# A change to a kernel

A Trainium2 kernel in Tile. Each change is traced through the code before it is run; then its result is given, and at the end why.

## The inputs

From the reference program:

~~~python
kernel_name = 'mk_conv_attn_hybrid_d2_conv_nchw384_bd3b13'
~~~

The reference program's inputs, by name, type and shape:

~~~text
x: float32 [8, 384, 32, 32]
L0_conv_norm_w: float32 [384]
L0_conv_in_proj_w: float32 [768, 384]
L0_conv_conv1d_w: float32 [384, 4]
L0_conv_conv1d_b: float32 [384]
L0_conv_x_proj_w: float32 [56, 384]
L0_conv_dt_proj_w: float32 [384, 24]
L0_conv_dt_proj_b: float32 [384]
L0_conv_A_log: float32 [384, 16]
L0_conv_D_param: float32 [384]
L0_conv_out_proj_w: float32 [384, 384]
L0_conv_scale_mod: float32 [1]
L0_conv_dw_w: float32 [384, 3, 3]
L0_conv_dw_b: float32 [384]
L0_conv_res_scale: float32 [1]
L1_attn_Wq: float32 [384, 384]
L1_attn_bq: float32 [384]
L1_attn_Wk: float32 [384, 384]
L1_attn_bk: float32 [384]
L1_attn_Wv: float32 [384, 384]
L1_attn_bv: float32 [384]
L1_attn_Wo: float32 [384, 384]
L1_attn_bo: float32 [384]
L1_ffn_c_fc_1: float32 [1536, 32]
L1_ffn_c_fc_2: float32 [1, 12]
L1_ffn_c_proj_1: float32 [32, 1536]
L1_ffn_c_proj_2: float32 [12, 1]
~~~

## The kernel

This version passes the check below. Parts that the changes do not touch are left out, as marked.

~~~python
from contextlib import ExitStack
import concourse.bass as bass
import concourse.tile as tile
from concourse import mybir
from concourse._compat import with_exitstack
from concourse.masks import make_causal_mask, make_identity
F32 = mybir.dt.float32
BF16 = mybir.dt.bfloat16
AF = mybir.ActivationFunctionType
ALU = mybir.AluOpType
AX = mybir.AxisListType
PSUM = bass.MemoryType.PSUM
DRAM = bass.MemoryType.DRAM
P = 128
B, C, H, W = 8, 384, 32, 32
L = H * W
CT = C // P
HALF = 512
NH = L // HALF
RH = HALF // W
NS = 16
# ... lines 22 to 27 stand in the diff
FT = FF // P
KI, KO = 32, 12
RG = P // KI
COLS = {}
_n = 0
for _name, _w in (
    ("norm_w", 1), ("conv1d_b", 1), ("dt_b", 1), ("D", 1), ("dw_b", 1),
    ("bq", 1), ("bk", 1), ("bo", 1), ("fc2", 1),
    ("conv1d_w", 4), ("dw_w", 9), ("A_log", NS),
):
    COLS[_name] = (_n, _w)
    _n += _w
NCOL = _n
@with_exitstack
def conv_attn_hybrid_kernel(
    ctx: ExitStack,
    tc: tile.TileContext,
    x: bass.AP,
    chan: bass.AP,
    in_wT: bass.AP,
    xp_wT: bass.AP,
    dt_wT: bass.AP,
    out_wT: bass.AP,
    scale_mod: bass.AP,
    res_scale: bass.AP,
    Wq: bass.AP,
    Wk: bass.AP,
    Wv: bass.AP,
    bv: bass.AP,
    Wo: bass.AP,
    fc1T: bass.AP,
    proj1T: bass.AP,
    proj2: bass.AP,
    out: bass.AP,
):
    nc = tc.nc
    const = ctx.enter_context(tc.tile_pool(name="const", bufs=1))
    dram = ctx.enter_context(tc.tile_pool(name="dram", bufs=1, space=DRAM))
    ident = const.tile([P, P], F32, name="ident")
    make_identity(nc, ident)
    ones = const.tile([P, P], F32, name="ones")
    nc.gpsimd.memset(ones, 1.0)
    eps6 = const.tile([P, 1], F32, name="eps6")
    nc.gpsimd.memset(eps6, 1e-6)
    eps5 = const.tile([P, 1], F32, name="eps5")
    nc.gpsimd.memset(eps5, 1e-5)
    cv = const.tile([P, CT, NCOL], F32, name="cv")
    nc.sync.dma_start(cv, chan.rearrange("(c p) k -> p c k", p=P))
    def col(name, c, k=0):
        i = COLS[name][0] + k
        return cv[:, c, i : i + 1]
    x1d = [dram.tile([C, L], F32, name=f"x1d_{b}", tag=f"x1d_{b}") for b in range(B)]
    def mm(out_, lhsT, rhs, first, last):
        nc.tensor.matmul(out_, lhsT=lhsT, rhs=rhs, start=first, stop=last)
    def rsqrt_mean(dst, ssum, eps):
        nc.scalar.activation(dst, ssum, AF.Ln, bias=eps, scale=1.0 / C)
# ... lines 84 to 95 stand in the diff
        w_xp = w0.tile([P, CT, P], F32, name="w_xp")
        nc.gpsimd.memset(w_xp, 0.0)
        xp_w = xp_wT.rearrange("(c p) e -> p c e", p=P)
        for c in range(CT):
            nc.sync.dma_start(w_xp[:, :, c * KI : c * KI + RANK], xp_w[:, :, 0:RANK])
        nc.sync.dma_start(w_xp[:, :, CT * KI : P], xp_w[:, :, RANK:XD])
        w_dt = w0.tile([P, P], F32, name="w_dt")
        for c in range(CT):
            nc.sync.dma_start(w_dt[c * KI : c * KI + RANK, :], dt_wT[:, c * P : (c + 1) * P])
        w_out = w0.tile([P, CT, C], F32, name="w_out")
        nc.sync.dma_start(w_out, out_wT.rearrange("(c p) e -> p c e", p=P))
        res = w0.tile([P, 1], F32, name="res")
        nc.sync.dma_start(res, res_scale.partition_broadcast(P))
        rsm = w0.tile([P, 1], F32, name="rsm")
        nc.sync.dma_start(rsm, scale_mod.partition_broadcast(P))
# ... lines 111 to 116 stand in the diff
            for j in range(GJ):
                nc.sync.dma_start(
                    nA[e * NS : (e + 1) * NS, :].rearrange("n (a j) -> n a j", j=GJ)[:, :, j],
                    chan.rearrange("(a e j) k -> e j k a", e=GC, j=GJ)[e, j, a0 : a0 + NS, :],
# ... lines 121 to 134 stand in the diff
        nc.gpsimd.memset(one, 1.0)
        for base, sign in ((0, 1), (NS - 1, -1)):
            nc.gpsimd.affine_select(
                one, one, pattern=[[-sign * NS, GC]], compare_op=ALU.is_ge, fill=0.0, base=base,
                channel_multiplier=sign,
# ... lines 140 to 416 stand in the diff
    sm = ctx.enter_context(tc.tile_pool(name="sm", bufs=6))
    psp_ = ctx.enter_context(tc.tile_pool(name="psp", bufs=3, space=PSUM))
    psc_ = ctx.enter_context(tc.tile_pool(name="psc", bufs=2, space=PSUM))
    wts = {}
    for name, src in (("q", Wq), ("k", Wk), ("v", Wv), ("o", Wo)):
        wts[name] = w1.tile([P, CT, C], F32, name=f"w_{name}")
        nc.sync.dma_start(wts[name], src.rearrange("(c p) e -> p c e", p=P))
    bvb = w1.tile([P, C], F32, name="bvb")
    nc.sync.dma_start(bvb, bv.partition_broadcast(P))
    w_fc1 = w1.tile([P, FT // RG, P], F32, name="w_fc1")
    for r in range(RG):
        nc.sync.dma_start(
            w_fc1[r * KI : (r + 1) * KI], fc1T.rearrange("i (a r e) -> r i a e", r=RG, e=P)[r]
        )
    w_p1 = w1.tile([P, FT, KI], F32, name="w_p1")
    nc.sync.dma_start(w_p1, proj1T.rearrange("(f p) i -> p f i", p=P))
    neg = w1.tile([P, P], F32, name="neg")
    make_causal_mask(nc, neg, mask_val=-1e30)
    kr1 = w1.tile([P, CT, RG, KI], F32, name="kr1")
    for c in range(CT):
        nc.vector.tensor_scalar_mul(kr1[:, c], ones.rearrange("p (r i) -> p r i", i=KI), col("fc2", c))
        for base, sign in ((c * P, 1), (KO - 1 - c * P, -1)):
            nc.gpsimd.affine_select(
                kr1[:, c], kr1[:, c], pattern=[[0, RG], [-sign * KO, KI]], compare_op=ALU.is_ge, fill=0.0,
                base=base, channel_multiplier=sign,
            )
    kr2 = w1.tile([P, C], F32, name="kr2")
    nc.sync.dma_start(kr2, proj2.partition_broadcast(P))
    for r in range(RG):
        k2 = kr2[r * KI : (r + 1) * KI]
        for base, sign in ((0, 1), (KO - 1, -1)):
            nc.gpsimd.affine_select(
                k2, k2, pattern=[[sign, C]], compare_op=ALU.is_ge, fill=0.0, base=base,
                channel_multiplier=-sign * KO,
            )
    def pair(name):
        return psp_.tile([P, 2, HALF], F32, tag="s", name=name)
    def wide(name):
        return pair(name).rearrange("p a t -> p (a t)")
    def halves():
        return [slice(hf * HALF, (hf + 1) * HALF) for hf in range(NH)]
    def layernorm(dst, src, n):
        pm = wide(f"pm_{n}")
        for hs in halves():
            for c in range(CT):
                mm(pm[:, hs], ones, src[:, c, hs], c == 0, c == CT - 1)
        for c in range(CT):
            nc.vector.scalar_tensor_tensor(dst[:, c, :], pm, -1.0 / C, src[:, c, :], ALU.mult, ALU.add)
        pv = wide(f"pv_{n}")
        sqs = []
        for c in range(CT):
            sq = att.tile([P, L], F32, tag="w4k", name=f"lsq_{n}_{c}", bufs=5)
            nc.scalar.activation(sq, dst[:, c, :], AF.Square)
            sqs.append(sq)
        for hs in halves():
            for c in range(CT):
                mm(pv[:, hs], ones, sqs[c][:, hs], c == 0, c == CT - 1)
        rs = att.tile([P, L], F32, tag="w4k", name=f"lrs_{n}", bufs=5)
        rsqrt_mean(rs, pv, eps5)
        for c in range(CT):
            nc.gpsimd.tensor_mul(dst[:, c, :], dst[:, c, :], rs)
    def start(b):
        x1 = tok.tile([P, CT, L], F32, tag="x1", name=f"x1_{b}")
        nc.sync.dma_start(x1, x1d[b].rearrange("(c p) t -> p c t", p=P))
        xn = tok.tile([P, CT, L], F32, tag="xn", name=f"xn_{b}")
        layernorm(xn, x1, f"a{b}")
        qT = tok.tile([P, CT, L], F32, tag="qT", name=f"qT_{b}", bufs=1)
        kT = tok.tile([P, CT, L], F32, tag="kT", name=f"kT_{b}", bufs=1)
        v = tok.tile([P, L // P, C], F32, tag="v", name=f"v_{b}", bufs=1)
        for m in range(CT):
            for w, dst in (("q", qT), ("k", kT)):
                pq = wide(f"p{w}_{b}_{m}")
                for hs in halves():
                    for c in range(CT):
                        mm(pq[:, hs], wts[w][:, c, m * P : (m + 1) * P], xn[:, c, hs], c == 0, c == CT - 1)
                if w == "q":
                    nc.vector.tensor_scalar(
                        dst[:, m, :], pq, col("bq", m), HD**-0.5, ALU.add, ALU.mult
                    )
                else:
                    nc.scalar.activation(dst[:, m, :], pq, AF.Identity, bias=col("bk", m))
        for t in range(L // P):
            pv = psc_.tile([P, HALF], F32, tag="c", name=f"pvv_{b}_{t}")
            for c in range(CT):
                mm(pv[:, 0:C], xn[:, c, t * P : (t + 1) * P], wts["v"][:, c, :], c == 0, c == CT - 1)
            nc.vector.tensor_add(v[:, t, :], pv[:, 0:C], bvb)
        return x1, qT, kT, v
    def attend(b, hp, hf, qT, kT, v, cT):
        pc = psc_.tile([P, HALF], F32, tag="c", name=f"pc_{b}_{hp}_{hf}")
        nq = HALF // P
        n = f"{b}_{hp}_{hf}"
        top, bottom = slice(0, HD), slice(HD, P)
        pT = att.tile([P, 2, (hf + 1) * nq, nq, P], F32, tag=f"pT{hf}", name=f"pT_{n}", bufs=1)
        for qi in range(nq):
            i = hf * nq + qi
            nk = (i + 1) * P
            segs = [(k0, min(nk, k0 + HALF)) for k0 in range(0, nk, HALF)]
            ss = []
            nmax = sm.tile([P, 2, 2], F32, tag="nmax", name=f"nmax_{n}_{qi}")
            for g, (k0, k1) in enumerate(segs):
                s = pair(f"s_{n}_{qi}_{g}")
                ss.append(s)
                diag = k1 == nk
                for hh, r in enumerate((top, bottom)):
                    mm(s[:, hh, 0 : k1 - k0], qT[r, hp, i * P : nk], kT[r, hp, k0:k1], True, not diag)
                if diag:
                    for hh in range(2):
                        mm(s[:, hh, i * P - k0 : k1 - k0], ident, neg, False, True)
                nc.vector.tensor_reduce(nmax[:, g, :], s[:, :, 0 : k1 - k0], AX.X, ALU.max, negate=True)
# ... lines 526 to 528 left out
            p = att.tile([P, 2, L], F32, tag="w8k", name=f"p_{n}_{qi}", bufs=2)
            for hh in range(2):
                for g, (k0, k1) in enumerate(segs):
                    nc.scalar.activation(
                        p[:, hh, k0:k1], ss[g][:, hh, 0 : k1 - k0], AF.Exp, bias=nmax[:, 0, hh : hh + 1],
# ... lines 534 to 538 left out
            for hh in range(2):
                nc.gpsimd.tensor_scalar(
                    p[:, hh, 0:nk], p[:, hh, 0:nk], den[:, 0, hh : hh + 1], 1.0, ALU.mult, ALU.mult
                )
                for j0 in range(0, i + 1, 4):
                    j1 = min(i + 1, j0 + 4)
                    t = psc_.tile([P, 4, P], F32, tag="c", name=f"t_{n}_{hh}_{qi}_{j0}")
                    for j in range(j0, j1):
                        nc.tensor.transpose(t[:, j - j0, :], p[:, hh, j * P : (j + 1) * P], ident)
                    if j0 == 0:
                        nc.vector.tensor_copy(pT[:, hh, j0:j1, qi, :], t[:, 0 : j1 - j0, :])
                    else:
                        nc.scalar.copy(pT[:, hh, j0:j1, qi, :], t[:, 0 : j1 - j0, :])
        nj = (hf + 1) * nq
        for j in range(nj):
            q0 = max(0, j - hf * nq)
            for hh, r in enumerate((top, bottom)):
                head = 2 * hp + hh
                mm(
                    pc[r, q0 * P : HALF],
# ... lines 559 to 563 left out
        nc.scalar.copy(cT[:, hp, hf * HALF : (hf + 1) * HALF], pc)
    def project(b, x1, cT):
        for m in range(CT):
            po = wide(f"po_{b}_{m}")
            for hs in halves():
                for c in range(CT):
                    mm(po[:, hs], wts["o"][:, c, m * P : (m + 1) * P], cT[:, c, hs], c == 0, c == CT - 1)
            nc.vector.scalar_tensor_tensor(x1[:, m, :], po, col("bo", m), x1[:, m, :], ALU.add, ALU.add)
    def feed_forward(b, x1):
        xn = tok.tile([P, CT, L], F32, tag="xn", name=f"xn2_{b}")
        layernorm(xn, x1, f"f{b}")
        y = att.tile([P, L], F32, tag="y", name=f"y_{b}", bufs=1)
        py = wide(f"pyf_{b}")
        for hs in halves():
            for c in range(CT):
                mm(py[:, hs], kr1[:, c].rearrange("p r i -> p (r i)"), xn[:, c, hs], c == 0, c == CT - 1)
        nc.vector.tensor_copy(y, py)
        z = att.tile([P, L], F32, tag="y2", name=f"zf_{b}", bufs=1)
        for hf, hs in enumerate(halves()):
            pz = psc_.tile([P, HALF], F32, tag="c", name=f"pzf_{b}_{hf}")
            for a in range(FT // RG):
                for r0 in range(0, RG, 2):
                    ph = pair(f"ph_{b}_{hf}_{a}_{r0}")
                    for r in (r0, r0 + 1):
                        rows_ = slice(r * KI, (r + 1) * KI)
                        mm(ph[:, r - r0, :], w_fc1[rows_, a, :], y[rows_, hs], True, True)
                    g = att.tile([P, 2, HALF], F32, tag="w4k", name=f"g_{b}_{hf}_{a}_{r0}", bufs=5)
                    nc.scalar.activation(g, ph, AF.Gelu)
                    for r in (r0, r0 + 1):
                        mm(
                            pz[r * KI : (r + 1) * KI, :], w_p1[:, a * RG + r, :], g[:, r - r0, :], a == 0,
                            a == FT // RG - 1,
                        )
            nc.vector.tensor_copy(z[:, hs], pz)
        ob = out[b].rearrange("(c p) h w -> c p (h w)", p=P)
        for m in range(CT):
            pe = wide(f"pe_{b}_{m}")
            for hs in halves():
                mm(pe[:, hs], kr2[:, m * P : (m + 1) * P], z[:, hs], True, True)
            nc.vector.tensor_add(x1[:, m, :], pe, x1[:, m, :])
            nc.sync.dma_start(ob[m], x1[:, m, :])
    for b in range(B):
        x1, qT, kT, v = start(b)
        cT = tok.tile([P, CT, L], F32, tag="xn", name=f"cT_{b}")
        for hp in range(HEADS // 2):
            for hf in range(NH):
# ... lines 610 to 612 left out
def _layout(i):
    import numpy as np
    g = {k: np.asarray(a) for k, a in i.items()}
    l0, at, ff = "L0_conv_", "L1_attn_", "L1_ffn_"
    cols = {
        "norm_w": g[l0 + "norm_w"],
        "conv1d_b": g[l0 + "conv1d_b"],
        "dt_b": g[l0 + "dt_proj_b"],
        "D": g[l0 + "D_param"],
        "dw_b": g[l0 + "dw_b"],
        "bq": g[at + "bq"],
        "bk": g[at + "bk"],
        "bo": g[at + "bo"],
        "fc2": np.tile(g[ff + "c_fc_2"].reshape(-1), KI),
        "conv1d_w": g[l0 + "conv1d_w"],
        "dw_w": g[l0 + "dw_w"].reshape(C, 9),
        "A_log": g[l0 + "A_log"],
    }
    chan = np.concatenate([cols[k].reshape(C, w) for k, (_, w) in COLS.items()], axis=1)
    return {
        "x": g["x"],
        "chan": chan,
# ... lines 635 to 640 left out
        "Wq": g[at + "Wq"],
        "Wk": g[at + "Wk"],
        "Wv": g[at + "Wv"],
# ... lines 644 to 649 left out
_OUT = ((B, C, H, W), "float32")
def kernel(**inputs):
# ... lines 652 to 655 left out
    arrays, args = {}, []
    for name, a in _layout(inputs).items():
        a = np.ascontiguousarray(a)
        arrays[f"in_{name}"] = a
        args.append(nc.dram_tensor(f"in_{name}", a.shape, mybir.dt.from_np(a.dtype), kind="ExternalInput").ap())
    args.append(nc.dram_tensor("out_0", _OUT[0], mybir.dt.from_np(np.dtype(_OUT[1])), kind="ExternalOutput").ap())
# ... lines 662 to 665 left out
~~~

## The check

Each version is built for the chip and then run in the instruction-level simulator with its race detector on. The run must end, and the outputs must be finite and agree with the reference within bounds. A version can fail by a data race, a semaphore race, a deadlock, NaN or inf, wrong values, a read of memory that it has not written, or a refusal by the build. The simulator fills memory that was never written with NaN and refuses most reads of bytes that still belong to an earlier tile. Tile gives a tile its slot at its first write; tiles of one tag take their slots in the order in which the code first writes them, while other ready work may be reordered; a deadlock over slots is found when the kernel is built.

## Change 1, to the kernel above

~~~diff
--- before.py
+++ after.py
@@ -22,6 +22,9 @@
 RANK = 24
 GC = P // NS
 GJ = 4
+TAPS = 4
+WP = W + 2
+PADDED = (H + 2) * WP
 XD = RANK + 2 * NS
 HEADS, HD = 6, 64
 FF = 1536
@@ -84,12 +87,11 @@
         nc.scalar.activation(dst, dst, AF.Exp, scale=-0.5)
     with ExitStack() as s0:
         w0 = s0.enter_context(tc.tile_pool(name="w0", bufs=1))
-        big = s0.enter_context(tc.tile_pool(name="big", bufs=1))
-        tmp = s0.enter_context(tc.tile_pool(name="tmp", bufs=4))
-        scan = s0.enter_context(tc.tile_pool(name="scan", bufs=2))
+        bg = s0.enter_context(tc.tile_pool(name="bg", bufs=2))
+        scan = s0.enter_context(tc.tile_pool(name="scan", bufs=1))
         dsc = s0.enter_context(tc.tile_pool(name="dsc", bufs=1, space=DRAM))
-        psm = s0.enter_context(tc.tile_pool(name="psm", bufs=2, space=PSUM))
-        psd = s0.enter_context(tc.tile_pool(name="psd", bufs=2, space=PSUM))
+        psm = s0.enter_context(tc.tile_pool(name="psm", bufs=3, space=PSUM))
+        psb = s0.enter_context(tc.tile_pool(name="psb", bufs=3, space=PSUM))
         psy = s0.enter_context(tc.tile_pool(name="psy", bufs=1, space=PSUM))
         w_in = w0.tile([P, CT, 2 * C], F32, name="w_in")
         nc.sync.dma_start(w_in, in_wT.rearrange("(c p) e -> p c e", p=P))
@@ -111,6 +113,9 @@
         nc.vector.tensor_mul(rsm, rsm, res)
         hres = w0.tile([P, 1], F32, name="hres")
         nc.vector.tensor_scalar_mul(hres, res, 0.5)
+        hdw = w0.tile([P, CT, 1], F32, name="hdw")
+        i0 = COLS["dw_b"][0]
+        nc.vector.tensor_scalar_mul(hdw, cv[:, :, i0 : i0 + 1], 0.5)
         a0 = COLS["A_log"][0]
         nA = w0.tile([P, C // GC], F32, name="nA")
         for e in range(GC):
@@ -121,14 +126,10 @@
                 )
         nc.scalar.activation(nA, nA, AF.Exp)
         nc.vector.tensor_scalar_mul(nA, nA, -1.0)
-        dup32 = w0.tile([P, GC, NS], F32, name="dup32")
+        dup8 = w0.tile([P, GC, 1], F32, name="dup8")
         dup = w0.tile([P, P], BF16, name="dup")
-        nc.vector.tensor_reduce(
-            dup32[:, :, 0], ident.rearrange("p (a e) -> p e a", e=GC), AX.X, ALU.max
-        )
-        nc.vector.tensor_copy(
-            dup.rearrange("p (e n) -> p e n", n=NS), dup32[:, :, 0:1].to_broadcast([P, GC, NS])
-        )
+        nc.vector.tensor_reduce(dup8[:, :, 0], ident.rearrange("p (a e) -> p e a", e=GC), AX.X, ALU.max)
+        nc.vector.tensor_copy(dup.rearrange("p (e n) -> p e n", n=NS), dup8.to_broadcast([P, GC, NS]))
         sel = w0.tile([P, GJ, GC, GJ], F32, name="sel")
         nc.gpsimd.memset(sel, 0.0)
         one = w0.tile([P, GC], F32, name="one")
@@ -140,277 +141,406 @@
             )
         for j in range(GJ):
             nc.vector.tensor_copy(sel[:, j, :, j], one)
-        dg1 = w0.tile([P, CT, 4, P], F32, name="dg1")
-        dg2 = w0.tile([P, CT, 9, P], F32, name="dg2")
-        for c in range(CT):
-            for k in range(4):
-                nc.vector.tensor_scalar_mul(dg1[:, c, k, :], ident, col("conv1d_w", c, k))
-            for k in range(9):
-                nc.gpsimd.tensor_scalar_mul(dg2[:, c, k, :], ident, col("dw_w", c, k))
-        def d32(name):
-            return [dsc.tile([C, L], F32, name=f"{name}_{b}", tag=f"{name}_{b}") for b in range(B)]
-        dud = d32("dud")
+        eye32 = w0.tile([P, KI], F32, name="eye32")
+        nc.vector.tensor_reduce(eye32, ident.rearrange("p (a m) -> p m a", m=KI), AX.X, ALU.max)
+        NG = C // KI
+        wc = []
+        for d in range(2):
+            tap = w0.tile([P, NG], F32, name=f"tap_{d}")
+            for k in range(TAPS):
+                i = COLS["conv1d_w"][0] + (TAPS - 1 - k if d else k)
+                nc.sync.dma_start(tap[k * KI : (k + 1) * KI, :], chan.rearrange("(g p) k -> k p g", p=KI)[i])
+            w = w0.tile([P, NG, KI], F32, name=f"wc_{d}")
+            nc.vector.tensor_mul(
+                w, eye32.unsqueeze(1).to_broadcast([P, NG, KI]), tap.unsqueeze(2).to_broadcast([P, NG, KI])
+            )
+            wc.append(w)
+        R3 = 3 * KI
+        tap2 = w0.tile([P, 3, NG], F32, name="tap2")
+        for dx in range(3):
+            for dy in range(3):
+                i = COLS["dw_w"][0] + dy * 3 + dx
+                nc.sync.dma_start(
+                    tap2[dx * KI : (dx + 1) * KI, dy, :], chan.rearrange("(g p) k -> k p g", p=KI)[i]
+                )
+        wd = w0.tile([P, 3, NG, KI], F32, name="wd")
+        for dy in range(3):
+            nc.vector.tensor_mul(
+                wd[0:R3, dy], eye32[0:R3].unsqueeze(1).to_broadcast([R3, NG, KI]),
+                tap2[0:R3, dy, :].unsqueeze(2).to_broadcast([R3, NG, KI]),
+            )
+        def d32(name, n=B):
+            return [dsc.tile([C, L], F32, name=f"{name}_{b}", tag=f"{name}_{b}") for b in range(n)]
+        usd = d32("usd")
         zd = d32("zd")
         based = d32("based")
         ygd = d32("ygd")
+        urd = [dsc.tile([C, L + 6], F32, name=f"urd_{b}", tag=f"urd_{b}") for b in range(2)]
+        xpd = [dsc.tile([C, PADDED], F32, name=f"xpd_{b}", tag=f"xpd_{b}") for b in range(2)]
         ded = [[dsc.tile([C, L], F32, name=f"ded_{b}_{d}", tag=f"ded_{b}_{d}") for d in range(2)] for b in range(B)]
         dusd = [
             [dsc.tile([3, C, L], BF16, name=f"dusd_{b}_{d}", tag=f"dusd_{b}_{d}") for d in range(2)]
             for b in range(B)
         ]
         bcd = [[dsc.tile([2 * NS, L], F32, name=f"bcd_{b}_{d}", tag=f"bcd_{b}_{d}") for d in range(2)] for b in range(B)]
-        def t2k(name):
-            return tmp.tile([P, HALF], F32, tag="t2k", name=name)
-        def t6k(name, dt=F32):
-            return tmp.tile([P, CT, HALF], dt, tag="t6k", name=name, bufs=7)
+        zero = w0.tile([P, CT, 3], F32, name="zero")
+        nc.gpsimd.memset(zero, 0.0)
+        for i in range(2):
+            for o in (0, L + 3):
+                nc.sync.dma_start(
+                    urd[i].rearrange("(c p) t -> p c t", p=P)[:, :, o : o + 3], zero
+                )
+        def t4(name):
+            return bg.tile([P, L], F32, tag="t4", name=name, bufs=10)
         def ps(name):
             return psm.tile([P, HALF], F32, tag="m", name=name)
-        def halfof(t, hf):
-            return t.rearrange("(c p) t -> p c t", p=P)[:, :, hf * HALF : (hf + 1) * HALF]
-        def rows(t, c, hf, dy=0, dx=0):
-            return t[:, c, 1 + hf * RH + dy : 1 + hf * RH + dy + RH, 1 + dx : 1 + dx + W]
         def grid(t):
             return t.rearrange("p (r w) -> p r w", w=W)
+        def half(hf):
+            return slice(hf * HALF, (hf + 1) * HALF)
+        def chans(c):
+            return slice(c * P, (c + 1) * P)
+        def inside(t, c, hf):
+            return t[:, c].rearrange("p (h w) -> p h w", w=WP)[:, 1 + hf * RH : 1 + (hf + 1) * RH, 1 : 1 + W]
+        class Later:
+            def __init__(self):
+                self.at, self.queue = 0, []
+            def put(self, *args):
+                self.queue.append((self.at + 2, args))
+            def step(self):
+                self.at += 1
+                while self.queue and self.queue[0][0] <= self.at:
+                    nc.sync.dma_start(*self.queue.pop(0)[1])
+            def flush(self):
+                while self.queue:
+                    nc.sync.dma_start(*self.queue.pop(0)[1])
+        later = Later()
         def inputs(b):
-            xp = big.tile([P, CT, H + 2, W + 2], F32, tag="xp", name=f"xp_{b}")
-            ur = big.tile([P, CT, L + 6], F32, tag="ur", name=f"ur_{b}")
-            nc.gpsimd.memset(xp[:, :, 0 : H + 2 : H + 1, :], 0.0)
-            nc.gpsimd.memset(xp[:, :, 1 : H + 1, 0 : W + 2 : W + 1], 0.0)
-            nc.gpsimd.memset(ur[:, :, 0:3], 0.0)
-            nc.gpsimd.memset(ur[:, :, L + 3 : L + 6], 0.0)
-            xb = x[b].rearrange("(c p) h w -> p c (h w)", p=P)
+            xp = bg.tile([P, CT, PADDED], F32, tag="x14", name=f"xp_{b}", bufs=1)
+            xg = xp.rearrange("p c (h w) -> p c h w", w=WP)
+            xt, sq = [], []
+            for c in range(CT):
+                t = t4(f"xt_{b}_{c}")
+                nc.sync.dma_start(t, x[b, chans(c)].rearrange("p h w -> p (h w)"))
+                xt.append(t)
+            nc.gpsimd.memset(xg[:, :, 0 : H + 2 : H + 1, :], 0.0)
+            nc.gpsimd.memset(xg[:, :, 1 : H + 1, 0 : W + 2 : W + 1], 0.0)
+            yield 3
+            for c in range(CT):
+                t = t4(f"sq_{b}_{c}")
+                nc.scalar.activation(t, xt[c], AF.Square)
+                sq.append(t)
+                yield 1
+            pss = []
             for hf in range(NH):
-                xt = t6k(f"xt_{b}_{hf}")
-                nc.sync.dma_start(xt, xb[:, :, hf * HALF : (hf + 1) * HALF])
-                pss = ps(f"pss_{b}_{hf}")
+                t = ps(f"pss_{b}_{hf}")
                 for c in range(CT):
-                    sq = t2k(f"sq_{b}_{hf}_{c}")
-                    nc.scalar.activation(sq, xt[:, c, :], AF.Square)
-                    mm(pss, ones, sq, c == 0, c == CT - 1)
-                yield
-                rs = t2k(f"rs_{b}_{hf}")
-                rsqrt_mean(rs, pss, eps6)
+                    mm(t, ones, sq[c][:, half(hf)], c == 0, c == CT - 1)
+                pss.append(t)
+                yield 2.6
+            for t in pss:
+                rsqrt_mean(t, t, eps6)
+            yield 2
+            for hf in range(NH):
                 for c in range(CT):
                     nc.vector.scalar_tensor_tensor(
-                        rows(xp, c, hf), grid(xt[:, c, :]), col("norm_w", c), grid(rs),
+                        inside(xp, c, hf), grid(xt[c][:, half(hf)]), col("norm_w", c), grid(pss[hf]),
                         ALU.mult, ALU.mult,
                     )
-                yield
-                for m in range(CT):
-                    pu = ps(f"pu_{b}_{hf}_{m}")
+                yield 2
+            for c in range(CT):
+                later.put(xpd[b % 2][chans(c)], xp[:, c])
+            for m in range(CT):
+                ut = t4(f"ut_{b}_{m}")
+                for hf in range(NH):
+                    pu = ps(f"pu_{b}_{m}_{hf}")
                     for c in range(CT):
-                        mm(grid(pu), w_in[:, c, m * P : (m + 1) * P], rows(xp, c, hf), c == 0, c == CT - 1)
-                    nc.scalar.copy(ur[:, m, 3 + hf * HALF : 3 + (hf + 1) * HALF], pu)
-                    yield
-            du_ = big.tile([P, CT, L], F32, tag="du", name=f"du_{b}")
+                        mm(grid(pu), w_in[:, c, chans(m)], inside(xp, c, hf), c == 0, c == CT - 1)
+                    nc.scalar.copy(ut[:, half(hf)], pu)
+                    yield 2.6
+                later.put(urd[b % 2][chans(m), 3 : 3 + L], ut)
+            zs = []
+            for m in range(CT):
+                z = t4(f"z_{b}_{m}")
+                for hf in range(NH):
+                    pz = ps(f"pz_{b}_{m}_{hf}")
+                    for c in range(CT):
+                        mm(grid(pz), w_in[:, c, C + m * P : C + (m + 1) * P], inside(xp, c, hf), c == 0, c == CT - 1)
+                    nc.scalar.copy(z[:, half(hf)], pz)
+                    yield 2.6
+                zs.append(z)
+            later.flush()
+            us = [[t4(f"u_{b}_{d}_{c}") for c in range(CT)] for d in range(2)]
+            HT = HALF + 3
+            for c in range(CT):
+                for hf in range(NH):
+                    ct = bg.tile([P, GJ, HT], F32, tag="t8", name=f"ct_{b}_{c}_{hf}")
+                    src = urd[b % 2][chans(c)].rearrange("(g p) t -> p g t", p=KI)
+                    for k in range(TAPS):
+                        o = hf * HALF + k
+                        nc.sync.dma_start(ct[k * KI : (k + 1) * KI], src[:, :, o : o + HT])
+                    if c == 0 and hf == 0:
+                        for z in zs:
+                            nc.scalar.activation(z, z, AF.Silu)
+                        for m in range(CT):
+                            later.put(zd[b][chans(m)], zs[m])
+                        yield 5
+                    for d in range(2):
+                        pc = ps(f"pc_{b}_{c}_{hf}_{d}")
+                        for g in range(RG):
+                            mm(
+                                pc[g * KI : (g + 1) * KI, :], wc[d][:, c * RG + g, :],
+                                ct[:, g, 3 * d : 3 * d + HALF], True, True,
+                            )
+                        nc.scalar.activation(us[d][c][:, half(hf)], pc, AF.Identity, bias=col("conv1d_b", c))
+                        yield 1
             for d in range(2):
+                for c in range(CT):
+                    nc.scalar.activation(us[d][c], us[d][c], AF.Silu)
+            yield 7
+            yield from local(b, xp)
+            for d in range(2):
+                yield from steps_of(b, d, us)
+        def local(b, xp):
+            HW = (RH + 2) * WP
+            for c in range(CT):
+                xr = t4(f"xr_{b}_{c}")
+                nc.sync.dma_start(xr, x[b, chans(c)].rearrange("p h w -> p (h w)"))
                 for hf in range(NH):
-                    yield from unit(b, d, hf, ur, du_)
-            yield from gate_and_local(b, xp)
-        n_inputs = 10 + 32 + 30
-        def unit(b, d, hf, ur, du_):
-            n = f"{b}_{d}_{hf}"
-            hs = slice(hf * HALF, (hf + 1) * HALF)
-            u = t6k(f"u_{n}")
-            for c in range(CT):
-                pc = ps(f"pc_{n}_{c}")
-                for k in range(4):
-                    o = hf * HALF + (k if d == 0 else 6 - k)
-                    mm(pc, dg1[:, c, k, :], ur[:, c, o : o + HALF], k == 0, k == 3)
-                nc.scalar.activation(u[:, c, :], pc, AF.Identity, bias=col("conv1d_b", c))
-                yield
-            nc.scalar.activation(u, u, AF.Silu)
-            px = ps(f"px_{n}")
-            for c in range(CT):
-                mm(px, w_xp[:, c, :], u[:, c, :], c == 0, c == CT - 1)
-            xd = tmp.tile([P, HALF], F32, tag="xd", name=f"xd_{n}", bufs=2)
-            nc.scalar.copy(xd, px)
-            nc.sync.dma_start(bcd[b][d][:, hs], xd[CT * KI : P, :])
-            yield
-            e, de = t6k(f"e_{n}"), t6k(f"de_{n}")
-            for c in range(CT):
-                pd = ps(f"pd_{n}_{c}")
-                r = slice(c * KI, c * KI + RANK)
-                mm(pd, w_dt[r, :], xd[r, :], True, True)
-                nc.scalar.activation(e[:, c, :], pd, AF.Abs, bias=col("dt_b", c))
-                nc.scalar.activation(de[:, c, :], pd, AF.Relu, bias=col("dt_b", c))
-            yield
-            nc.scalar.activation(e, e, AF.Exp, scale=-1.0)
-            ln = t6k(f"ln_{n}")
-            nc.scalar.activation(ln, e, AF.Ln, bias=ones[:, 0:1])
-            cor = t6k(f"cor_{n}")
-            nc.vector.tensor_scalar(cor, e, 1.0, 1.0, ALU.add, ALU.subtract)
-            nc.gpsimd.tensor_sub(cor, e, cor)
-            nc.gpsimd.tensor_add(de, de, cor)
-            yield
-            nc.gpsimd.tensor_add(de, de, ln)
-            for r in range(RG):
-                nc.sync.dma_start(
-                    ded[b][d].rearrange("(c a r) t -> r a c t", a=KI, r=RG)[r, :, :, hs], de[r * KI : (r + 1) * KI]
-                )
-            nc.gpsimd.tensor_mul(de, de, u)
-            for c in range(CT):
-                if d == 0:
-                    nc.scalar.mul(du_[:, c, hs], u[:, c, :], col("D", c))
-                else:
+                    dt_ = bg.tile([P, GJ, HW], F32, tag="t10", name=f"dt_{b}_{c}_{hf}")
+                    src = xpd[b % 2][chans(c)].rearrange("(g p) t -> p g t", p=KI)
+                    for dx in range(3):
+                        o = hf * RH * WP + dx
+                        nc.sync.dma_start(dt_[dx * KI : (dx + 1) * KI, :, 0 : HW - 2], src[:, :, o : o + HW - 2])
+                    yield 0.5
+                    pw = ps(f"pw_{b}_{c}_{hf}")
+                    for dy in range(3):
+                        for g in range(RG):
+                            rhs = dt_[0:R3, g, dy * WP : (dy + RH) * WP].rearrange("p (r w) -> p r w", w=WP)
+                            mm(
+                                grid(pw[g * KI : (g + 1) * KI, :]), wd[0:R3, dy, c * RG + g, :], rhs[:, :, 0:W],
+                                dy == 0, dy == 2,
+                            )
+                    nc.scalar.activation(pw, pw, AF.Tanh, scale=0.5, bias=hdw[:, c, :])
+                    yield 2.6
                     nc.vector.scalar_tensor_tensor(
-                        du_[:, c, hs], u[:, c, :], col("D", c), du_[:, c, hs], ALU.mult, ALU.add
-                    )
-            if d == 1:
-                nc.sync.dma_start(halfof(dud[b], hf), du_[:, :, hs])
-            yield
-            for k in range(3):
-                part = t6k(f"part_{n}_{k}", BF16)
-                if k < 2:
-                    nc.scalar.copy(part, de)
-                    nc.gpsimd.tensor_sub(de, de, part)
-                else:
-                    nc.scalar.copy(part, de)
-                nc.sync.dma_start(halfof(dusd[b][d][k], hf), part)
-            yield
-        def gate_and_local(b, xp):
-            zs, lfs = [], []
-            for hf in range(NH):
-                z = t6k(f"z_{b}_{hf}")
-                for m in range(CT):
-                    pz = ps(f"pz_{b}_{hf}_{m}")
-                    for c in range(CT):
-                        mm(grid(pz), w_in[:, c, C + m * P : C + (m + 1) * P], rows(xp, c, hf), c == 0, c == CT - 1)
-                    nc.scalar.copy(z[:, m, :], pz)
-                    yield
-                zs.append(z)
-            for hf in range(NH):
-                lf = t6k(f"lf_{b}_{hf}")
-                for m in range(CT):
-                    pw = ps(f"pw_{b}_{hf}_{m}")
-                    for k in range(9):
-                        mm(grid(pw), dg2[:, m, k, :], rows(xp, m, hf, k // 3 - 1, k % 3 - 1), k == 0, k == 8)
-                        if k % 3 == 2:
-                            yield
-                    nc.scalar.activation(lf[:, m, :], pw, AF.Identity, bias=col("dw_b", m))
-                lfs.append(lf)
-            for hf in range(NH):
-                nc.scalar.activation(zs[hf], zs[hf], AF.Silu)
-                nc.sync.dma_start(halfof(zd[b], hf), zs[hf])
-                nc.scalar.activation(lfs[hf], lfs[hf], AF.Tanh, scale=0.5)
-            for hf in range(NH):
-                lf = lfs[hf]
-                for m in range(CT):
-                    xr = t2k(f"xr_{b}_{hf}_{m}")
-                    nc.sync.dma_start(
-                        xr, x[b, m * P : (m + 1) * P].rearrange("p h w -> p (h w)")[:, hf * HALF : (hf + 1) * HALF]
+                        grid(pw), grid(pw), 1.0, inside(xp, c, hf), ALU.add, ALU.mult
                     )
                     nc.vector.scalar_tensor_tensor(
-                        grid(lf[:, m, :]), grid(lf[:, m, :]), 1.0, rows(xp, m, hf), ALU.add, ALU.mult
+                        xr[:, half(hf)], pw, hres, xr[:, half(hf)], ALU.mult, ALU.add
                     )
-                    nc.vector.scalar_tensor_tensor(xr, lf[:, m, :], hres, xr, ALU.mult, ALU.add)
-                    nc.sync.dma_start(based[b][m * P : (m + 1) * P, hf * HALF : (hf + 1) * HALF], xr)
-                    yield
-        def scans(b, step):
-            bc = []
-            for d in range(2):
-                t = scan.tile([P, 2, L], F32, tag=f"bc{d}", name=f"bc_{b}_{d}", bufs=1)
-                for k in range(2):
-                    nc.sync.dma_start(
-                        t[:, k, :], bcd[b][d][k * NS : (k + 1) * NS, :].unsqueeze(0).to_broadcast([GC, NS, L])
+                    yield 1.3
+                later.put(based[b][chans(c)], xr)
+        def steps_of(b, d, us):
+            xd = t4(f"xd_{b}_{d}")
+            for hf in range(NH):
+                px = ps(f"px_{b}_{d}_{hf}")
+                for c in range(CT):
+                    mm(px, w_xp[:, c, :], us[d][c][:, half(hf)], c == 0, c == CT - 1)
+                nc.scalar.copy(xd[:, half(hf)], px)
+                yield 2.6
+            later.put(bcd[b][d], xd[CT * KI : P, :])
+            if d == 0:
+                for c in range(CT):
+                    t = t4(f"us_{b}_{c}")
+                    nc.gpsimd.tensor_add(t, us[0][c], us[1][c])
+                    later.put(usd[b][chans(c)], t)
+                    yield 2.3
+            for c in range(CT):
+                n = f"{b}_{d}_{c}"
+                e, de = t4(f"e_{n}"), t4(f"de_{n}")
+                r = slice(c * KI, c * KI + RANK)
+                for hf in range(NH):
+                    pd = ps(f"pd_{n}_{hf}")
+                    mm(pd, w_dt[r, :], xd[r, half(hf)], True, True)
+                    nc.scalar.activation(e[:, half(hf)], pd, AF.Abs, bias=col("dt_b", c))
+                    nc.scalar.activation(de[:, half(hf)], pd, AF.Relu, bias=col("dt_b", c))
+                    yield 1.4
+                nc.scalar.activation(e, e, AF.Exp, scale=-1.0)
+                ln = t4(f"ln_{n}")
+                nc.scalar.activation(ln, e, AF.Ln, bias=ones[:, 0:1])
+                yield 2
+                cor = t4(f"cor_{n}")
+                nc.vector.tensor_scalar(cor, e, 1.0, 1.0, ALU.add, ALU.subtract)
+                yield 1
+                nc.gpsimd.tensor_sub(cor, e, cor)
+                yield 2.3
+                nc.gpsimd.tensor_add(de, de, cor)
+                yield 2.3
+                nc.gpsimd.tensor_add(de, de, ln)
+                to = ded[b][d].rearrange("(c a r) t -> r c a t", a=KI, r=RG)
+                for r in range(RG):
+                    later.put(to[r, c], de[r * KI : (r + 1) * KI])
+                yield 2.3
+                du = us[d][c]
+                nc.gpsimd.tensor_mul(du, de, du)
+                yield 2.3
+                for k in range(3):
+                    part = bg.tile([P, L], BF16, tag="t2", name=f"part_{n}_{k}")
+                    nc.scalar.copy(part, du)
+                    later.put(dusd[b][d][k, chans(c)], part)
+                    yield 1
+                    if k < 2:
+                        nc.gpsimd.tensor_sub(du, du, part)
+                        yield 2.3
+        def finish_image(b):
+            yg = []
+            for c in range(CT):
+                t = t4(f"yg_{b}_{c}")
+                nc.sync.dma_start(t, ygd[b][chans(c)])
+                yg.append(t)
+            yield 3
+            for m in range(CT):
+                xo = t4(f"xo_{b}_{m}")
+                nc.sync.dma_start(xo, based[b][chans(m)])
+                yield 0.5
+                for hf in range(NH):
+                    pg = ps(f"pg_{b}_{m}_{hf}")
+                    for c in range(CT):
+                        mm(pg, w_out[:, c, chans(m)], yg[c][:, half(hf)], c == 0, c == CT - 1)
+                    nc.vector.scalar_tensor_tensor(
+                        xo[:, half(hf)], pg, rsm, xo[:, half(hf)], ALU.mult, ALU.add
                     )
-                bc.append(t)
-            for c in range(CT):
-                y = psy.tile([P, NH, HALF], F32, tag="y", name=f"y_{b}_{c}")
-                for d in range(2):
-                    n = f"{b}_{c}_{d}"
-                    srcs = dusd[b][d][:, c * P : (c + 1) * P, :].rearrange("k (r e j) t -> k r j e t", r=RG, e=GC)
-                    ch = ded[b][d][c * P : (c + 1) * P, :].rearrange("(e g) t -> g e t", e=GC)
-                    for j in range(GJ):
-                        du3 = scan.tile([P, L], BF16, tag="du3", name=f"du3_{n}_{j}", bufs=4)
-                        for r in range(RG):
-                            nc.sync.dma_start(du3[r * KI : r * KI + 3 * GC], srcs[:, r, j])
-                        hs_ = []
-                        for r in range(RG):
-                            hs_.append(group_scan(f"{n}_{j}_{r}", c, d, j, r, ch, du3, bc[d]))
-                            if r == RG - 1:
-                                for hf in range(NH):
-                                    for q in range(RG):
-                                        mm(
-                                            y[q * KI : (q + 1) * KI, hf, :], sel[:, j].rearrange("p e i -> p (e i)"),
-                                            hs_[q][:, hf * HALF : (hf + 1) * HALF],
-                                            d == 0 and j == 0, d == 1 and j == GJ - 1,
-                                        )
-                            step()
-                yt = scan.tile([P, L], F32, tag="yt", name=f"yt_{b}_{c}", bufs=1)
-                zt = scan.tile([P, L], F32, tag="zt", name=f"zt_{b}_{c}", bufs=1)
-                nc.sync.dma_start(yt, dud[b][c * P : (c + 1) * P, :])
-                nc.sync.dma_start(zt, zd[b][c * P : (c + 1) * P, :])
-                nc.vector.tensor_add(yt, y.rearrange("p a t -> p (a t)"), yt)
-                nc.gpsimd.tensor_mul(yt, yt, zt)
-                nc.sync.dma_start(ygd[b][c * P : (c + 1) * P, :], yt)
-        n_steps = CT * 2 * GJ * RG
-        def group_scan(n, c, d, j, r, ch, du3, bc):
-            dA = scan.tile([P, L], F32, tag="dA", name=f"dA_{n}", bufs=5)
-            nc.sync.dma_start(dA, ch[j * RG + r].unsqueeze(1).to_broadcast([GC, NS, L]))
-            g = c * (P // GC) + r * GJ + j
-            nc.scalar.activation(dA, dA, AF.Exp, scale=nA[:, g : g + 1])
-            b_ = psd.tile([P, L], F32, tag="b", name=f"b_{n}")
-            rr = slice(r * KI, r * KI + 3 * GC)
-            for hf in range(NH):
-                hs = slice(hf * HALF, (hf + 1) * HALF)
-                mm(b_[:, hs], dup[rr, :], du3[rr, hs], True, True)
-            nc.vector.tensor_mul(b_, b_, bc[:, 0, :])
-            h = scan.tile([P, L], F32, tag="h", name=f"h_{n}", bufs=6)
-            rev = slice(None, None, -1) if d else slice(None)
-            nc.vector.tensor_tensor_scan(h[:, rev], dA[:, rev], b_[:, rev], 0.0, ALU.mult, ALU.add)
-            nc.gpsimd.tensor_mul(h, h, bc[:, 1, :])
-            return h
-        def finish_image(b):
-            for hf in range(NH):
-                yg = t6k(f"yg_{b}_{hf}")
-                nc.sync.dma_start(yg, halfof(ygd[b], hf))
-                for m in range(CT):
-                    xr = t2k(f"xo_{b}_{hf}_{m}")
-                    nc.sync.dma_start(xr, based[b][m * P : (m + 1) * P, hf * HALF : (hf + 1) * HALF])
-                    pg = ps(f"pg_{b}_{hf}_{m}")
-                    for c in range(CT):
-                        mm(pg, w_out[:, c, m * P : (m + 1) * P], yg[:, c, :], c == 0, c == CT - 1)
-                    nc.vector.scalar_tensor_tensor(xr, pg, rsm, xr, ALU.mult, ALU.add)
-                    nc.sync.dma_start(x1d[b][m * P : (m + 1) * P, hf * HALF : (hf + 1) * HALF], xr)
-                    yield
-        n_finish = 6
+                    yield 2.6
+                later.put(x1d[b][chans(m)], xo)
         class Beside:
-            def __init__(self):
-                self.gens, self.total, self.done, self.steps = [], 0, 0, 0
-            def add(self, gen, n):
-                self.gens.append(gen)
-                self.total += n
+            def __init__(self, *gens):
+                self.gens, self.done, self.total = list(gens), 0.0, None
             def one(self):
                 while self.gens:
-                    try:
-                        next(self.gens[0])
-                        return
-                    except StopIteration:
-                        self.gens.pop(0)
-            def step(self):
-                self.steps += 1
-                while self.done * n_steps < self.total * self.steps:
-                    self.one()
-                    self.done += 1
+                    w = next(self.gens[0], None)
+                    if w is not None:
+                        self.done += w
+                        return True
+                    self.gens.pop(0)
+                return False
+            def upto(self, amount):
+                while self.done < amount and self.one():
+                    pass
             def finish(self):
-                while self.gens:
-                    self.one()
-        first = inputs(0)
-        for _ in range(42):
-            next(first)
-        for b in range(B):
-            beside = Beside()
-            if b == 0:
-                beside.add(first, 30)
-            else:
-                beside.add(finish_image(b - 1), n_finish)
-            if b + 1 < B:
-                beside.add(inputs(b + 1), n_inputs)
-            scans(b, beside.step)
+                while self.one():
+                    later.step()
+        NSTEP = CT * 2 * GJ * RG
+        tiles = {}
+        def parts(k):
+            b, s = divmod(k, NSTEP)
+            return b, s // (2 * GJ * RG), s // (GJ * RG) % 2, s // RG % GJ, s % RG
+        def load(k):
+            b, c, d, j, r = parts(k)
+            if r == 0:
+                du3 = tiles["du3", k // RG] = scan.tile([P, L], BF16, tag="du3", name=f"du3_{k}", bufs=4)
+                src = dusd[b][d][:, chans(c)].rearrange("k (r e j) t -> k r j e t", r=RG, e=GC)
+                for q in range(RG):
+                    nc.sync.dma_start(du3[q * KI : q * KI + 3 * GC], src[:, q, j])
+            dA = tiles["dA", k] = scan.tile([P, L], F32, tag="dA", name=f"dA_{k}", bufs=6)
+            src = ded[b][d][chans(c)].rearrange("(e g) t -> g e t", e=GC)[j * RG + r]
+            nc.sync.dma_start(dA, src.unsqueeze(1).to_broadcast([GC, NS, L]))
+        def load_bc(b, d):
+            t = tiles["bc", b, d] = scan.tile([P, 2, L], F32, tag=f"bc{d}", name=f"bc_{b}_{d}")
+            for k in range(2):
+                nc.sync.dma_start(
+                    t[:, k, :], bcd[b][d][k * NS : (k + 1) * NS, :].unsqueeze(0).to_broadcast([GC, NS, L])
+                )
+        def decay(k):
+            b, c, d, j, r = parts(k)
+            g = c * (P // GC) + r * GJ + j
+            nc.scalar.activation(tiles["dA", k], tiles["dA", k], AF.Exp, scale=nA[:, g : g + 1])
+        def spread(k):
+            b, c, d, j, r = parts(k)
+            rr = slice(r * KI, r * KI + 3 * GC)
+            for hf in (1, 0) if d else (0, 1):
+                t = tiles["b", k, hf] = psb.tile([P, HALF], F32, tag="b", name=f"b_{k}_{hf}")
+                mm(t, dup[rr, :], tiles["du3", k // RG][rr, half(hf)], True, True)
+        def recur(k):
+            b, c, d, j, r = parts(k)
+            h = tiles["h", k] = scan.tile([P, L], F32, tag="h", name=f"h_{k}", bufs=6)
+            dA, bc = tiles.pop(("dA", k)), tiles["bc", b, d]
+            rev = slice(None, None, -1) if d else slice(None)
+            order = (1, 0) if d else (0, 1)
+            bs = {hf: tiles.pop(("b", k, hf)) for hf in order}
+            for hf in order:
+                nc.vector.tensor_mul(bs[hf], bs[hf], bc[:, 0, half(hf)])
+            for hf in order:
+                at = HALF if d else HALF - 1
+                first = 0.0 if hf == order[0] else h[:, at : at + 1]
+                nc.vector.tensor_tensor_scan(
+                    h[:, half(hf)][:, rev], dA[:, half(hf)][:, rev], bs[hf][:, rev], first, ALU.mult, ALU.add
+                )
+            nc.gpsimd.tensor_mul(h, h, bc[:, 1, :])
+        def sums(k):
+            b, c, d, j, r = parts(k)
+            if d == 0 and j == 0:
+                tiles["y"] = psy.tile([P, NH, HALF], F32, tag="y", name=f"y_{b}_{c}")
+            y = tiles["y"]
+            hs = [tiles.pop(("h", k - RG + 1 + q)) for q in range(RG)]
+            for hf in range(NH):
+                for q in range(RG):
+                    mm(
+                        y[q * KI : (q + 1) * KI, hf, :], sel[:, j].rearrange("p e i -> p (e i)"),
+                        hs[q][:, half(hf)], d == 0 and j == 0, d == 1 and j == GJ - 1,
+                    )
+        def load_gate(k):
+            b, c, d, j, r = parts(k)
+            tiles["us"] = scan.tile([P, L], F32, tag="us", name=f"yt_{b}_{c}")
+            nc.sync.dma_start(tiles["us"], usd[b][chans(c)])
+            tiles["zt"] = scan.tile([P, L], F32, tag="zt", name=f"zt_{b}_{c}")
+            nc.sync.dma_start(tiles["zt"], zd[b][chans(c)])
+        def gate(k):
+            b, c, d, j, r = parts(k)
+            t, y = tiles["us"], tiles["y"]
+            nc.vector.scalar_tensor_tensor(
+                t, t, col("D", c), y.rearrange("p a t -> p (a t)"), ALU.mult, ALU.add
+            )
+            nc.gpsimd.tensor_mul(t, t, tiles["zt"])
+            later.put(ygd[b][chans(c)], t)
+        NK = B * NSTEP
+        PER_C = 2 * GJ * RG
+        with tc.manual_schedule():
+            beside = Beside(inputs(0))
             beside.finish()
-        for _ in finish_image(B - 1):
-            pass
+            later.flush()
+            for d in range(2):
+                load_bc(0, d)
+            for k in range(6):
+                load(k)
+            for k in range(2):
+                decay(k)
+            spread(0)
+            for k in range(NK + 6):
+                b, s = divmod(k, NSTEP)
+                if k < NK:
+                    if s == 0:
+                        gens = ([inputs(b + 1)] if b + 1 < B else []) + ([finish_image(b - 1)] if b else [])
+                        beside = Beside(*gens)
+                        amount = (330 if b + 1 < B else 0) + (20 if b else 0)
+                    if b + 1 < B and s == NSTEP - 8:
+                        load_bc(b + 1, 0)
+                    if b and s == 6:
+                        load_bc(b, 1)
+                if 6 <= k + 5 < NK:
+                    load(k + 5)
+                if k + 2 < NK:
+                    decay(k + 2)
+                if k + 1 < NK:
+                    spread(k + 1)
+                if k < NK:
+                    recur(k)
+                if 2 <= k < NK + 2 and (k - 2) % RG == RG - 1:
+                    sums(k - 2)
+                if 4 <= k < NK + 4 and (k - 4) % PER_C == PER_C - 1:
+                    gate(k - 4)
+                if k < NK and s % PER_C == PER_C - 12:
+                    load_gate(k)
+                later.step()
+                if k < NK:
+                    beside.upto(amount * (s + 1 - 2) / (NSTEP - 16))
+                    if s == NSTEP - 9:
+                        beside.finish()
+                        later.flush()
+            later.flush()
+            beside = Beside(finish_image(B - 1))
+            beside.finish()
+            later.flush()
     w1 = ctx.enter_context(tc.tile_pool(name="w1", bufs=1))
     tok = ctx.enter_context(tc.tile_pool(name="tok", bufs=2))
     att = ctx.enter_context(tc.tile_pool(name="att", bufs=2))
~~~

### Trace

1. The diff, hunk by hunk.
 - Constants: `TAPS = 4`, `WP = 34`, `PADDED = 34*34 = 1156`.
 - Pools: `big`, `tmp` and `psd` go. `bg` comes in, `scan` has default bufs=1, PSUM has `psm` 3, `psb` 3 and `psy` 1.
 - `hdw`, a halved copy of `dw_b`, is new. `dup32` becomes `dup8`.
 - The diagonals `dg1` and `dg2` go. `eye32`, `tap_*`, `wc`, `tap2` and `wd` replace them, with DRAM scratch `urd`, `xpd` and `usd`, and a `zero` tile.
 - `t4` is one tag with ten slots of 4096 bytes. `Later` delays stores by two steps.
 - `inputs`, `local`, `steps_of` and `finish_image` are generators. `load`, `decay`, `spread`, `recur`, `sums` and `gate` form a pipeline inside `tc.manual_schedule()`.

2. PSUM space. `psm` takes 3 banks, `psb` 3, and `psy` one tile of 4 KiB, which is 2 banks. That makes 8 of 8 banks and fits.

3. SBUF space, in bytes per partition.
 - `w0`: `w_in` 9216, `w_xp` 1536, `w_dt` 512, `w_out` 4608, `nA` 192, `dup` 256, `sel` 512, `eye32` 128, `wc` 3072, `wd` 4608, and small tiles near 450, about 25,100.
 - `bg`: t4 40,960; x14 3*1156*4 = 13,872; t8 2*4*515*4 = 16,480; t10 2*4*612*4 = 19,584; t2 4096. Sum 94,992.
 - `scan`: du3 8192, dA 24,576, bc0 and bc1 16,384, h 24,576, us and zt 8192. Sum 81,920.
 - `const`: about 1,600.
 - The total is about 203,600. The Trainium skill's SBUF page gives about 208 KiB usable, 212,992 bytes. It fits with about 9 KiB to spare.

4. Are the new weights written and legal? `tap[k * KI : (k + 1) * KI, :]` fills partitions 0 to 127 for four taps. `tap2` fills 0 to 95 for three `dx`, and `wd[0:R3, dy]` is written and read only over 0:96. `eye32` reduces `p (a m) -> p m a` by max, so partition p has a one at p mod 32. The conv matmul with `wc` sums partitions k*32+i into output i, which is the four-tap sum. Output slices start at 0, 32, 64 and 96. Closed.

5. Are the padded reads covered? `urd` has zero pads at 0:3 and L+3:L+6, and the body is stored at `3 : 3 + L`. For hf=1 and k=3 the read spans 515 to 1030, and L+6 = 1030, so it stays in bounds. For d=1 the operand starts at column 3 with the reversed taps, giving offsets 3+k, which matches the old `6 - k` after the tap reversal. For `dt_`, hf=1 and dx=2 read from 16*34+2 = 546 over 610 elements, ending at 1156 = PADDED. The last matmul row for dy=2 starts at 17*34 = 578 and reads 32 columns to 610, inside the 610 loaded. Closed.

6. Operands. `nc.vector.scalar_tensor_tensor(grid(pw), grid(pw), 1.0, inside(xp, c, hf), ...)` has one PSUM input. The norm step reads SBUF `xt` and PSUM `pss`, again one PSUM input. GpSimd operands `cor`, `de`, `du`, `h` and `t` are all SBUF. Closed.

7. Do the t4 slots suffice in the first part of `inputs(0)`? Here `beside.finish()` runs one yield, then `later.step()`. `xt` and `sq` make 6. The `ut` tiles and `z` tiles make at most 6 before `later.flush()`. Then the convolutions write six tiles of `us = [[t4(...) for c in range(CT)] for d in range(2)]`, beside three `zs`: 9. The `zs` stores drain two yields after their put. No shortage yet.

8. In `local`, six `us` tiles stay live, since `steps_of` reads them. Each `xr` adds one, plus one pending in `later`: 8. In `steps_of(0, 0, us)`, `xd` is written, then three `us_{b}_{c}` sums. Each store leaves the queue two yields after its put. At the third sum the live tiles are six `us`, `xd`, the pending second sum and the third sum: 9. At the first Abs and Relu they are six `us`, `xd`, the last sum, `e` and `de`: exactly 10. The last sum's store is issued after that yield.

9. What follows for c=0? `ln = t4(...)` is written by `nc.scalar.activation(ln, e, AF.Ln, ...)`. Live: `us` 6, `xd`, `e`, `de`, `ln`, which is 10. Then `cor = t4(...)` is first written by `nc.vector.tensor_scalar(cor, e, 1.0, 1.0, ...)`. Can any of the ten be finished before this write?
 - `e` is read again by `nc.gpsimd.tensor_sub(cor, e, cor)`, which needs `cor`.
 - `de` is next used in `tensor_add(de, de, cor)`, which needs `cor`.
 - `ln` is read by `tensor_add(de, de, ln)`, after that `de`.
 - `us[0][0]` is read and rewritten by `tensor_mul(du, de, du)`, after `de`.
 - `us[0][1]` and `us[0][2]` are used the same way for c=1 and 2.
 - `us[1][0..2]` are read by the `px` matmuls of d=1.
 - `xd` is read by `mm(pd, w_dt[r, :], xd[r, half(hf)], ...)` for c=1 and c=2.
 All ten have a later use, so `cor` is the eleventh tile on ten slots.

10. Could another engine run ahead and free `xd` or `us[1]`? TensorE could issue the remaining `pd` matmuls: c=1 has two and c=2 has two, four tiles on `psm`'s three slots. Releasing the first needs its Abs into `e` for c=1. That `e` is a t4 tile whose first write comes after `cor`'s in tag order, and it has no slot either. So the fourth matmul cannot start and `xd` is not released. The d=1 `px` matmuls come after it and use the same `psm` tag, so `us[1]` stays held too. The wait is circular even if each engine only has to keep its own order.

11. Does the sequence occur certainly? It is in the first generator, before any scan step, with no dependence on timing. The store queue holds no t4 tile at that moment: `bcd` drained earlier and the last sum has gone. Even with an empty queue, 6+1+4 = 11. For later images, paced by `upto`, pending stores can only add to this.

12. Remaining places. `spread(k + 1)` writes two `psb` tiles before `recur(k)` reads the two of step k: four tiles on three slots. TensorE would wait for VectorE's scan of the first half. That resolves if engines proceed independently, and may not if slots are granted strictly in code order, so this alone is not certain. For `h`, `sums(k-2)` runs after `recur(k)`: 4 plus 2 is 6 tiles on 6 slots, fine. For `dA`, `load(k + 5)` precedes `recur(k)`: k to k+5 is 6 on 6, fine. Chained scans with `first = h[:, at : at + 1]` read index 511 forward and 512 in reverse, which are the ends of the half already scanned.

13. Weighing. Space, bounds and operands close. The t4 shortage at `cor` for b=0, d=0, c=0 comes first, holds on every schedule, and is a cycle over slots, which is found when the kernel is built. The `psb` excess is second and only possible. The forecast is a deadlock.

Verdict before the run: it deadlocks (chance of passing: 4 in 100).

### Result

The version deadlocked.

~~~text
DeadlockException: Deadlock detected!
Tile cor_0_0_0_683 (needed by I-684, InstTensorScalarPtr from kernel.py::364) is waiting for a slot of tag 't4' of pool 'bg' (bufs=10); all of that tag's slots are held by de_0_0_0_670, e_0_0_0_669, ln_0_0_0_681, u_0_0_0_400, u_0_0_1_401, u_0_0_2_402, u_0_1_0_403, u_0_1_1_404, u_0_1_2_405, xd_0_0_648.
Tile pd_0_0_2_1_744 (needed by I-745, InstMatmult from kernel.py::84) is waiting for a slot of tag 'm' of pool 'psm' (bufs=3); all of that tag's slots are held by pd_0_0_1_0_705, pd_0_0_1_1_710, pd_0_0_2_0_739.
If the tiles on a line above must be live at the same time, raise bufs= for their tag or give some of them another tag.
  line 792, in kernel: with tile.TileContext(nc) as tc:
~~~

## Trying a fix

Step 9 found it: `cor_0_0_0` is the eleventh live tile on `t4`'s `bufs=10`, and `pd_0_0_2_1` is step 10's consequence. Separately, for b=7 `upto` starts `finish_image(6)` at s=2, before `gate` at s=3 and its store at s=4 fill `ygd`.

~~~diff
--- before.py
+++ after.py
@@ -192,5 +192,5 @@
                 )
         def t4(name):
-            return bg.tile([P, L], F32, tag="t4", name=name, bufs=10)
+            return bg.tile([P, L], F32, tag="t4", name=name, bufs=11)
         def ps(name):
             return psm.tile([P, HALF], F32, tag="m", name=name)
@@ -534,5 +534,5 @@
                 later.step()
                 if k < NK:
-                    beside.upto(amount * (s + 1 - 2) / (NSTEP - 16))
+                    beside.upto(amount * (s + 1 - 6) / (NSTEP - 16))
                     if s == NSTEP - 9:
                         beside.finish()
~~~

Eleven slots hold six `us`, `xd`, `e`, `de`, `ln` and `cor`; SBUF grows 4096 bytes to about 207,800 of about 212,800. Side work now starts at s=6, after the last `ygd` store at s=4. In paced images sums still queued for storing also hold `t4` slots, but those needed drain by the next step, behind a load whose `dA` slot `recur` has already freed. That, the two `t2` slots and `psb` are the remaining risks. Chance of passing: 76 in 100.

The patched version passed the check.

The pass confirms that one more `t4` slot breaks the wait on every path the build ordered, with the stores queued in the paced images included. The patch cures the fault and keeps the change whole; it gives up 4,096 bytes per partition. The second hunk was not run alone, so the early `ygd` read is argued from the code and not proven. The patched version was not run on a chip. Adding `ln` to `de` before `cor` is written would instead bring the count at `cor` down to ten.

## Why change 1 failed

The deciding rule comes from the check's text: a tile takes its slot at first write, in code order within a tag, and a cycle over slots stops the build. Before the change, `xd` had its own tag and at the first write of `cor` each `unit` held only `u`, `e`, `de`, `ln` and `cor` on `t6k`, five tiles on seven slots.

For the second hunk the rule is another one: a load must stand in the code after the store whose data it reads, since Tile orders a read only after writes already written down.

On a chip. The build stops while the instructions are being ordered, so no program exists and nothing reaches a chip.

The trace in hindsight. Steps 8 to 11 decided it, and they hold: 6+1+4 = 11 on ten slots. The excess that step 12 left possible, four `psb` tiles on three slots, is still in the patched version, which leaves `spread` and that pool alone; its pass settles that doubt for the build and the simulator. One more `t4` slot adds 4,096 bytes, within the 9 KiB spare of step 3. The trace did not follow `finish_image` beside the last image, where 20*(2+1-2)/80 = 0.25 already lets its `ygd` loads be written at s=2.

To carry over. When a rewrite puts many long-lived tiles on one shared tag, count the live tiles at each first write and ask whether any holder's last use comes before it. Follow holders through the PSUM tag too, since readers that would free them may wait on the same tag. Where side work is paced by a formula, evaluate it at the first and last rounds and check that each load still follows its store.
